# A change to a kernel

A Trainium2 kernel in raw Bass. Each change is traced through the code before it is run; then its result is given, and at the end why.

## The inputs

The reference program's inputs, by name, type and shape:

~~~text
x: float32 [16, 128, 128]
ctx_1024: float32 [16, 128, 128]
fside_BxS2_0: float32 [16, 128]
itok_BxS2_0_7: int32 [16, 128]
mask_BxS2_bf0: bool [16, 128]
L0_attn_w_qkv: float32 [128, 384]
L0_attn_w_out: float32 [128, 128]
L0_xattn_Wq: float32 [128, 128]
L0_xattn_Wk_b: float32 [8, 128, 128]
L0_xattn_Wv_b: float32 [8, 128, 128]
L0_xattn_Wo: float32 [128, 128]
L0_xattn_bo: float32 [128]
L0_ffn_in_proj_w: float32 [384, 128]
L0_ffn_in_proj_b: float32 [384]
L0_ffn_out_proj_w: float32 [128, 128]
L0_ffn_out_proj_b: float32 [128]
L0_ffn_ln1_g: float32 [128]
L0_ffn_ln1_b: float32 [128]
L0_ffn_ln2_g: float32 [128]
L0_ffn_ln2_b: float32 [128]
L0_ffn_wg: float32 [128, 8]
L0_ffn_w1: float32 [8, 128, 512]
L0_ffn_b1: float32 [8, 512]
L0_ffn_w2: float32 [8, 512, 128]
L0_ffn_b2: float32 [8, 128]
~~~

## The kernel

This version passes the check below. Parts that the changes do not touch are left out, as marked.

~~~python
import numpy as np
import concourse.bass as bass
from concourse import mybir
from contextlib import ExitStack
B, S, D = 16, 128, 128
H, HD = 16, 8
NBUCKET = 8
MH, MHD = 4, 32
E, FF = 8, 512
CAP = B * S // E
EPS = 1e-5
MASKED = float(2 ** 100)
QUADS = 4
T = 2 * B
PERIODS = range(-4, T + 6)
Y0_STATS, Y0_ROWS, Y0_TURN = 20, 21, 22
def live(t):
    return 0 <= t < T
SORT_TILES = 23
SORT_GROUP = 4
SORT_GROUPS = 6
SORT_FROM = 6
def sort_group(p):
    return p - SORT_FROM if 0 <= p - SORT_FROM < SORT_GROUPS else None
def tiles_of(i):
    return range(SORT_GROUP * i, min(SORT_GROUP * (i + 1), SORT_TILES))
def decoder_kernel(nc, x, ctx, fside, fsideT, itokT, pad, padT, w_qkv, w_out, wq, wkv, wo, bo,
# ... lines 28 to 31 left out
    ALU, ACT, AX = mybir.AluOpType, mybir.ActivationFunctionType, mybir.AxisListType
    FC = FF // 128
    nloads = [0]
    NPOS = S // B
    st = ExitStack()
    with st:
        def sb(name, shape, dt=f32):
            return st.enter_context(nc.sbuf_tensor(name, shape, dt))
        def sem(name):
            return st.enter_context(nc.semaphore(name))
        w_qkv_sb = sb("w_qkv_sb", [128, 3 * D])
        w_out_sb = sb("w_out_sb", [128, 2, D])
# ... lines 44 to 56 left out
        ident = sb("ident", [128, 128])
# ... lines 58 to 60 left out
        before = sb("before", [128, 128], bf16)
# ... lines 62 to 64 left out
        heads = sb("heads", [128, 2, QUADS])
# ... lines 66 to 89 left out
        xn = sb("xn", [128, D])
        xnT = sb("xnT", [128, S])
        kv_sb = sb("kv_sb", [128, B, 2 * D])
        mexp = sb("mexp", [128, E, D])
        qk_sb = sb("qk_sb", [128, 4, 2, S])
# ... lines 95 to 103 left out
        ofT = sb("ofT", [128, S])
        loop_room = p_sb[:, :, :, :, :].rearrange("p u j r k -> p (u j r k)")
        kTm, qTm = (loop_room[:, 1024 * i:1024 * (i + 1)].rearrange("p (u j k) -> p u j k", u=2, j=QUADS)
                    for i in range(2))
# ... lines 108 to 122 left out
        earlier = room[:, 6132:6196].rearrange("p (e f) -> p e f", e=NBUCKET)
# ... lines 124 to 145 left out
        def over_wkv(n, *dims):
            used[0] += n
            part = spare[:, used[0] - n:used[0]]
            return part.rearrange("p (a b) -> p a b", b=dims[0]) if dims else part
# ... lines 150 to 159 left out
        pick_bf = sb("pick_bf", [128, B, E], bf16)
        def kblk(rows, g, n):
            half = (kv_sb[rows, :, :].rearrange("p b n -> p (b n)"),
                    w1t_sb[rows, :, :, :].rearrange("p a b c -> p (a b c)"))[g // 8]\
                .rearrange("p (g j s) -> p g j s", g=B // 2, j=MH)
            return half[:, g % 8:g % 8 + n]
        ps = st.enter_context(nc.psum_tensor("ps", [128, 8, 512], f32))
        bank = [ps[:, i, :] for i in range(8)]
# ... lines 168 to 188 left out
        sT_done = [s["sT_0"], s["sT_1"], s["sT_2"], s["sT_3"]]
        block = st.enter_context(nc.Block())
        def bcast(v):
            return v.unsqueeze(2).broadcast_to([128, B, E])
        def group(g):
            return slice(32 * g, 32 * g + 32)
        def v_slots(t):
            pairs = vaug[:, t % 4, :, :].rearrange("p h c -> p (h c)").rearrange("p (m c) -> p m c", c=64)
            return bass.AP(pairs.tensor, pairs.offset, [list(pairs.ap[0]), [64, H // 2], [48, 2], [1, HD]])
        def keysT(t):
            return qk_sb[:, t % 4, 1, :]
        @block.sync
        def _(sp):
# ... lines 202 to 204 left out
            sp.dma_start(x_sb[:, 4:B, :], x[4:B].rearrange("b s d -> s b d")).then_inc(s["x_rest_in"], 16)
            sp.dma_start(w_out_sb[:, 0, :], w_out).then_inc(s["attn_w_in"], 16)
            sp.dma_start(ctx_sb[:, :, :], ctx.rearrange("b s d -> s b d")).then_inc(s["ctx_in"], 16)
            sp.wait_ge(s["zeros_ready"], 1)
# ... lines 209 to 214 left out
            sp.dma_start(wq_sb[:, :], wq).then_inc(s["xw_in"], 16)
            sp.dma_start(w_out_sb[:, 1, :], wo).then_inc(s["xw_in"], 16)
            sp.dma_start(bo_rows[:, :], bo.partition_broadcast(128)).then_inc(s["xw_in"], 16)
            loads = [(w1t_sb[:, :, :, :], w1t.rearrange("e (c p) d -> p e c d", p=128)),
# ... lines 219 to 230 left out
            def bucket_weights(i):
                for t in tiles_of(i):
                    e = sp.value_load(tile_bucket[0:1, t:t + 1], min_val=0, max_val=NBUCKET - 1)
                    sp.dma_start(wkv_sb[:, t % 8, :], wkv[bass.ds(e, 1), :, :].rearrange("o d n -> d (o n)"))\
                      .then_inc(wkv_in[i % 2], 16)
            def masks_to_rows(i):
                sp.wait_ge(s["xmask_ready"], 4 * i + 4)
                sp.wait_ge(s["xmaskT_ready"], 4 * i + 4)
                for a in range(2):
                    sp.dma_start(mask_rows[a, :, 4 * i:4 * i + 4, :], both_masks[:, a, 4 * i:4 * i + 4, :])\
                      .then_inc(s["masks_out"], 16)
            def masks_by_group(i):
                sp.wait_ge(s["masks_out"], 32 * i + 32)
                if i == 3:
                    for g in range(QUADS):
                        sp.wait_ge(sT_done[g], B + 4)
                for a in range(2):
                    rows = mask_rows[a, :, 4 * i:4 * i + 4, :].rearrange("(c r) b k -> r c (b k)", r=32)
                    for g in range(QUADS):
                        sp.dma_start(masks[i][group(g), a].rearrange("r c b k -> r c (b k)"), rows)\
                          .then_inc(masks_in[i], 16)
# ... lines 252 to 255 left out
            rows = ctx_sorted.rearrange("(t p) d -> p t d", p=128)
            sp.dma_start(srt[:, 0:SORT_GROUP, :], rows[:, 0:SORT_GROUP]).then_inc(s["sorted_in"], 16)
            sp.dma_start(srt[:, SORT_GROUP:SORT_TILES, :], rows[:, SORT_GROUP:]).then_inc(s["sorted_rest_in"], 16)
            for i in range(SORT_GROUPS):
                n = len(tiles_of(i))
                sp.wait_ge(s["kvs_copied"], 2 * i + 2)
                rows = kv_sorted[512 * i:512 * i + 128 * n].rearrange("(t p) n -> p t n", p=128)
                sp.dma_start(rows, kv_stage[:, i % 2, 0:n, :]).then_inc(kvs_stored[i % 2], 16)
                if i + 2 < SORT_GROUPS:
                    bucket_weights(i + 2)
# ... lines 266 to 283 left out
        def _(dve):
# ... lines 285 to 294 left out
            def negative_pick():
                dve.wait_ge(s["consts_in"], 48)
                dve.tensor_copy(negsel[:, :, :], heads[:, 1, :].unsqueeze(2).broadcast_to([128, QUADS, S]))\
                   .then_inc(s["ones_ready"], 1)
            def scale_wq():
                dve.wait_ge(s["wqkv_in"], 16)
                dve.tensor_scalar(w_qkv_sb[:, 0:D], w_qkv_sb[:, 0:D], HD ** -0.5, None, ALU.mult)\
                   .then_inc(s["wq_ready"], 1)
            def norm_stats(t):
                if t == 0:
                    dve.wait_ge(s["x_in"], 16)
                if t == 1:
                    dve.wait_ge(s["x_more_in"], 16)
                if t == 4:
                    dve.wait_ge(s["x_rest_in"], 16)
                if t >= B:
                    dve.wait_ge(s["resid_done"], t - B + 1)
                dve.bn_stats(stats[:, :], x_sb[:, t % B, :]).then_inc(s["bn_step"], 1)
            def norm_aggregate(t):
                dve.wait_ge(s["bn_step"], 2 * t + 1)
                if t >= 1:
                    dve.wait_ge(s["xn_ready"], t)
                dve.bn_aggr(mv[:, :], stats[:, :]).then_inc(s["bn_step"], 1)
            def norm_variance(t):
                dve.wait_ge(s["bn_step"], 2 * t + 2)
                if t >= 1:
                    dve.wait_ge(s["pow_done"], t)
                dve.tensor_scalar(veps[:, :], mv[:, 1:2], EPS, None, ALU.add).then_inc(s["veps_ready"], 1)
            def norm_rows(t):
                dve.wait_ge(s["pow_done"], t + 1)
                if t >= 1:
                    dve.wait_ge(s["xT_done"], t)
                dve.tensor_scalar(xn[:, :], x_sb[:, t % B, :], mv[:, 0:1], rstd[:, :],
                                  ALU.subtract, ALU.mult).then_inc(s["xn_ready"], 1)
            def spread(dst, rows):
                return dve.tensor_tensor(dst, rows.unsqueeze(1).broadcast_to([128, QUADS, S]),
                                         heads[:, 0, :].unsqueeze(2).broadcast_to([128, QUADS, S]), ALU.mult)
            def keys_by_head(t):
                if t == 0:
                    dve.wait_ge(s["consts_in"], 48)
                dve.wait_ge(s["qk_copied"], t + 1)
                if t >= 2:
                    dve.wait_ge(s["s_low"], 2 * t - 2)
                    dve.wait_ge(s["s_high"], 2 * t - 2)
                spread(kTm[:, t % 2, :, :], keysT(t)).then_inc(s["kTm_ready"], 1)
            def queries_by_head(t):
                dve.wait_ge(s["qk_copied"], t + 1)
                if t >= 2:
                    for g in range(QUADS):
                        dve.wait_ge(sT_done[g], t - 1)
                spread(qTm[:, t % 2, :, :], qk_sb[:, t % 4, 0, :]).then_inc(s["qTm_ready"], 1)
            def maxima(t):
                m4 = m_pad[:, :].rearrange("p (g c) -> p g c", c=32)
                if t >= 1:
                    dve.wait_ge(s["mT_done"], t)
                dve.wait_ge(s["s_low"], 2 * t + 2)
                dve.tensor_reduce(m4[:, 0:2, 0:QUADS], ps[:, 0:2, :].rearrange("p g (j k) -> p g j k", j=QUADS),
                                  AX.X, ALU.max).then_inc(s["max_low"], 1)
                dve.wait_ge(s["s_high"], 2 * t + 2)
                dve.tensor_reduce(m4[:, 2:4, 0:QUADS], ps[:, 2:4, :].rearrange("p g (j k) -> p g j k", j=QUADS),
                                  AX.X, ALU.max).then_inc(s["max_high"], 1)
            def divide(t):
                dve.wait_ge(s["oTT_done"], t + 1)
                o16 = bank[3][:, 0:2 * S].rearrange("p (h c) -> p h c", c=16)
                dve.reciprocal(rden[:, :], o16[:, :, HD]).then_inc(s["den_done"], 1)
                dve.wait_ge(s["den_done"], t + 1)
                if t >= 2:
                    dve.wait_ge(s["fT_done"], t - 1)
                dve.tensor_tensor(o_sb[:, t % 2, :].rearrange("p (h d) -> p h d", d=HD), o16[:, :, 0:HD],
                                  rden[:, :].unsqueeze(2).broadcast_to([128, H, HD]),
                                  ALU.mult).then_inc(s["o_ready"], 1)
            def residual(t):
                if t >= B:
                    dve.wait_ge(s["bo_added"], t - B + 1)
                dve.wait_ge(s["proj_done"], t + 1)
                rows = x_sb[:, t % B, :]
                dve.tensor_tensor(rows, rows, bank[2][:, 128:256], ALU.add).then_inc(s["resid_done"], 1)
            def bucket_hots():
                dve.wait_ge(s["sort_in"], 48)
                dve.tensor_copy(itok_f, itokT_i[:, :]).then_inc(s["sort_step"], 1)
                dve.wait_ge(s["sort_step"], 1)
                dve.tensor_tensor(hotT, itok_f.unsqueeze(2).broadcast_to([128, B, NBUCKET]),
                                  bucket_no.unsqueeze(1).broadcast_to([128, B, NBUCKET]), ALU.is_equal)\
                   .then_inc(s["counting"], 1)
                dve.wait_ge(s["counting"], 1)
                dve.tensor_reduce(over[:, :, 0], hotT.rearrange("p b e -> p e b"), AX.X, ALU.add)\
                   .then_inc(s["sort_step"], 1)
                dve.wait_ge(s["sort_step"], 2)
                dve.tensor_copy(bucket_sums, over[:, :, 0]).then_inc(s["counting"], 1)
            def bucket_slots():
                done = [2]
                def settle(ins):
                    done[0] += 1
                    ins.then_inc(s["sort_step"], 1)
                    dve.wait_ge(s["sort_step"], done[0])
                dve.wait_ge(s["counts_copied"], 1)
# ... lines 391 to 408 left out
            def pad_masks():
                dve.wait_ge(s["times_in"], 64)
                dve.tensor_scalar(negpad, pad_words[:, :, :].bitcast(mybir.dt.uint8), MASKED, -MASKED,
                                  ALU.mult, ALU.add).then_inc(s["negpad_ready"], 1)
                dve.tensor_scalar(negpadT[:, :], padT_words[:, :].bitcast(mybir.dt.uint8), MASKED, -MASKED,
                                  ALU.mult, ALU.add).then_inc(s["negpad_ready"], 1)
                dve.wait_ge(s["negpad_ready"], 2)
            def cross_masks(b):
                dve.scalar_tensor_tensor(xmask[:, b, :], tk[:, b, :], tq[:, b:b + 1], negpad[:, b, :],
                                         ALU.is_le, ALU.mult).then_inc(s["xmask_ready"], 1)
                dve.tensor_scalar(xmaskT[:, b, :], tk[:, b, :], tq[:, b:b + 1], negpadT[:, b:b + 1],
                                  ALU.is_ge, ALU.mult).then_inc(s["xmaskT_ready"], 1)
            def y0_stats(b):
                dve.wait_ge(s["resid_done"], B + b + 1)
                dve.bn_stats(st16[:, b, :], x_sb[:, b, :]).then_inc(s["st_step"], 1)
            def y0_variance(b):
                dve.wait_ge(s["st_step"], b + 1)
                dve.bn_aggr(mv16[:, b, :], st16[:, b, :]).then_inc(s["mv_step"], 1)
                dve.wait_ge(s["mv_step"], b + 1)
                dve.tensor_scalar(ve16[:, b:b + 1], mv16[:, b:b + 1, 1], EPS, None, ALU.add)\
                    .then_inc(s["ve_ready"], 1)
            def y0_rows(b):
                dve.wait_ge(s["rs_ready"], b + 1)
                dve.tensor_scalar(y0[:, b, :], x_sb[:, b, :], mv16[:, b, 0:1], rs16[:, b:b + 1],
                                  ALU.subtract, ALU.mult).then_inc(s["y0_ready"], 1)
            for p in PERIODS:
# ... lines 435 to 444 left out
                if live(p + 4) and p != -1:
                    norm_stats(p + 4)
                if live(p - 2):
                    divide(p - 2)
                if live(p + 4) and p != -1:
                    norm_aggregate(p + 4)
                    norm_variance(p + 4)
                if p == -4:
                    scale_wq()
                if live(p - 3):
                    residual(p - 3)
                if p == T:
                    dve.wait_ge(s["ffn_w_in"], 16 * nloads[0])
                    dve.tensor_scalar(inw_sb[:, 0:D], inw_sb[:, 0:D], -MHD ** -0.5, None, ALU.mult)\
                        .then_inc(s["w_ffq_ready"], 1)
                    dve.tensor_scalar(inb_col[:, 0:1], inb_col[:, 0:1], -MHD ** -0.5, None, ALU.mult)\
                        .then_inc(s["w_ffq_ready"], 1)
                if live(p + 1):
                    queries_by_head(p + 1)
                if 0 <= p - Y0_STATS < B:
                    y0_stats(p - Y0_STATS)
                if live(p + 4) and p != -1:
                    norm_rows(p + 4)
                if p == -3:
                    bucket_hots()
                if p == -2:
                    negative_pick()
                if p == -1:
                    bucket_slots()
                if 0 <= p - Y0_STATS < B:
                    y0_variance(p - Y0_STATS)
# ... lines 476 to 485 left out
            for i in range(4):
# ... lines 487 to 489 left out
                for j in range(MH - 1):
                    rows = slice(MHD * j, MHD * (j + 1))
                    dve.tensor_scalar(kblk(rows, 4 * i, 4)[:, :, j, :], quad[2 * (i % 2) + 1][rows],
                                      inb_col[rows, 1:2], None, ALU.add).then_inc(s["k_ready"], 1)
            def mha_sum(n):
                dve.wait_ge(s["f_exped"], n + 1)
                dve.tensor_reduce(dsum[:, n, :], p_sb[:, (n // 4) % 2, n % 4, :, :], AX.X, ALU.add)\
                    .then_inc(s["f_sum"], 1)
                dve.wait_ge(s["f_sum"], n + 1)
                dve.reciprocal(drec[:, n, :], dsum[:, n, :]).then_inc(s["f_drec"], 1)
# ... lines 500 to 506 left out
            def z_stats(b, k):
                dve.wait_ge(s["z_ready"], B * k + b + 1)
                dve.bn_stats(st16[:, b, :], z16[:, b, :]).then_inc(s["st_step"], 1)
            def pair_variance(b, k):
                dve.wait_ge(s["st_step"], B * (k + 1) + b + 1)
                for a in (b - 1, b):
                    dve.bn_aggr(mv16[:, a, :], st16[:, a, :]).then_inc(s["mv_step"], 1)
                dve.wait_ge(s["mv_step"], B * (k + 1) + b + 1)
                dve.tensor_scalar(ve16[:, b - 1:b + 1], mv16[:, b - 1:b + 1, 1], EPS, None, ALU.add)\
                    .then_inc(s["ve_ready"], 1)
            def z_scaled(b, k, scale):
                dve.wait_ge(s["mv_step"], B * (k + 1) + b + 1)
                dve.scalar_tensor_tensor(z16[:, b, :], z16[:, b, :], mv16[:, b, 0:1], scale, ALU.subtract, ALU.mult)\
                   .then_inc(s["w_ready"], 1)
            def z_rows(b, k, bias, dst, done):
                dve.wait_ge(s["rs_ready"], B + k * (B // 2) + b // 2 + 1)
                dve.wait_ge(s["w_ready"], B * k + b + 1)
                dve.scalar_tensor_tensor(dst[:, b, :], z16[:, b, :], rs16[:, b:b + 1], bias, ALU.mult, ALU.add)\
                   .then_inc(s[done], 1)
# ... lines 526 to 540 left out
            routed = [0]
            def route(ins):
                routed[0] += 1
                ins.then_inc(s["route_step"], 1)
                dve.wait_ge(s["route_step"], routed[0])
            logits = bank[6][:, 0:B * E].rearrange("p (b e) -> p b e", e=E)
# ... lines 547 to 562 left out
            for m in range(B + 5):
# ... lines 564 to 572 left out
                if 0 <= b < B:
                    dve.wait_ge(s["ffn_done"], b + 1)
                    dve.scalar_tensor_tensor(z16[:, b, :], bank[4 + b % 4][:, 0:D], gate[:, b:b + 1], y1[:, b, :],
                                             ALU.mult, ALU.add).then_inc(s["z_ready"], 1)
                if m >= 5:
                    z_rows(m - 5, 1, x_sb[:, m - 5, :], y0, "out_rows")
# ... lines 579 to 585 left out
        def _(pool):
            pool.wait_ge(s["ones_ready"], 2)
            def norm_power(t):
                pool.wait_ge(s["veps_ready"], t + 1)
                if t >= 1:
                    pool.wait_ge(s["xn_ready"], t)
                pool.tensor_tensor(rstd[:, :], veps[:, :], minus_half[:, :], ALU.pow)\
                    .then_inc(s["pow_done"], 1)
            def scatter_ctx(b):
                if b == 0:
                    pool.wait_ge(s["ctx_in"], 16)
                    pool.wait_ge(s["zero_rows"], 16)
                    pool.wait_ge(s["slots_ready"], 1)
                pool.indirect_dma_start(ctx_sorted[:, :], bass.IndirectOffsetOnAxis(slot_i[:, b:b + 1], 0),
                                        ctx_sb[:, b, :], None).then_inc(s["scattered"], 16)
            def gather_kv(b):
                if b == 0:
                    for done in kvs_stored:
                        pool.wait_ge(done, 8 * SORT_GROUPS)
                pool.indirect_dma_start(kv_sb[:, b, :], None, kv_sorted[:, :],
                                        bass.IndirectOffsetOnAxis(slot_i[:, b:b + 1], 0)).then_inc(kv_in[b // 2], 16)
            def v_place(t):
                pool.wait_ge(kv_in[(t - B) // 2], 32)
                pool.wait_ge(s["pv_done"], t - 2)
                pool.tensor_copy(v_slots(t), kv_sb[:, t - B, D:2 * D].rearrange("p (m w d) -> p m w d", w=2, d=HD))\
                    .then_inc(s["v_placed"], 1)
            def add_bo(t):
                if t == B:
                    pool.wait_ge(s["xw_in"], 48)
                pool.wait_ge(s["xn_ready"], t + 1)
                rows = x_sb[:, t % B, :]
                pool.tensor_tensor(rows, rows, bo_rows[:, :], ALU.add).then_inc(s["bo_added"], 1)
            def y0_power(b):
                pool.wait_ge(s["ve_ready"], b + 1)
                pool.tensor_tensor(rs16[:, b:b + 1], ve16[:, b:b + 1], half16[:, b:b + 1], ALU.pow)\
                    .then_inc(s["rs_ready"], 1)
# ... lines 622 to 644 left out
            pool.tensor_tensor(x_sb[:, :, :], x_sb[:, :, :], ln_rows[:, 3, :].unsqueeze(1).broadcast_to([128, B, D]),
                               ALU.add).then_inc(s["xb_ready"], 1)
            pool.wait_ge(s["f_xT_done"], B)
            pool.tensor_tensor(y0, y0, ob_rows[:, :].unsqueeze(1).broadcast_to([128, B, D]), ALU.add)\
# ... lines 649 to 655 left out
            def powers(k):
                for i in range(B // 2):
                    pool.wait_ge(s["ve_ready"], B + k * (B // 2) + i + 1)
                    pool.tensor_tensor(rs16[:, 2 * i:2 * i + 2], ve16[:, 2 * i:2 * i + 2], half16[:, 0:2], ALU.pow)\
                        .then_inc(s["rs_ready"], 1)
            powers(0)
            pool.wait_ge(s["crep_copied"], 1)
            pool.wait_ge(s["f_pT_done"], B)
            pool.tensor_tensor(cblk, crep[:, :].unsqueeze(1).broadcast_to([128, B, D]),
                               batchof[:, :].unsqueeze(2).broadcast_to([128, B, D]), ALU.mult)\
                                   .then_inc(s["cblk_ready"], 1)
            powers(1)
        @block.scalar
        def _(act):
            def turn_xn(t):
                act.wait_ge(s["xT_done"], t + 1)
                if t >= 4:
                    act.wait_ge(s["pv_done"], t - 3)
                if t >= 1:
                    act.wait_ge(s["qkv_done"], t)
                act.copy(xnT[:, :], bank[6 if t == 2 else 1][:, 256:384]).then_inc(s["xnT_copied"], 1)
            def turn_max(t):
                act.wait_ge(s["mT_done"], t + 1)
                if t >= 1:
                    for g in range(QUADS):
                        act.wait_ge(sT_done[g], t)
                act.copy(mT[:, :], bank[0][:, 0:128]).then_inc(s["mT_copied"], 1)
            def turn_heads(t):
                act.wait_ge(s["fT_done"], t + 1)
                if t >= 1:
                    act.wait_ge(s["proj_done"], t)
                act.copy(ofT[:, :], bank[2][:, 0:128]).then_inc(s["fT_copied"], 1)
            def exp_group(t, g):
                act.wait_ge(sT_done[g], t + 1)
                if g == 0 and t >= 2:
                    act.wait_ge(s["pv_done"], t - 1)
                act.activation(pT[:, t % 2, g, :, :], quad[4 + g], ACT.Exp).then_inc(s["exped"], 1)
            def copy_heads(t):
                act.wait_ge(s["pv_done"], t + 1)
                if t >= 2:
                    act.wait_ge(s["oTT_done"], t - 1)
                act.copy(oT[:, t % 2, :], bank[1][:, 0:2 * S]).then_inc(s["oT_copied"], 1)
            def copy_qk(t):
                act.wait_ge(s["qkv_done"], t + 1)
                if t >= 4:
                    act.wait_ge(s["qTm_ready"], t - 3)
                    act.wait_ge(s["kTm_ready"], t - 3)
                act.copy(qk_sb[:, t % 4, :, :], bank[5][:, 0:2 * S].rearrange("p (a k) -> p a k", a=2))\
                   .then_inc(s["qk_copied"], 1)
            def place_v(t):
                if t == 0:
                    act.wait_ge(s["ones_ready"], 7)
                if t >= 4:
                    act.wait_ge(s["pv_done"], t - 3)
                act.copy(v_slots(t), bank[5][:, 2 * S:3 * S].rearrange("p (m w d) -> p m w d", w=2, d=HD))\
                   .then_inc(s["v_copied"], 1)
            def copy_counts():
                act.wait_ge(s["counts_done"], 1)
                act.copy(counted, bank[7][:, 0:136]).then_inc(s["counts_copied"], 1)
            def copy_sorted(i):
                n = len(tiles_of(i))
                act.wait_ge(s["srtT_done"], i + 1)
                if i >= 1:
                    act.wait_ge(s["kvs_done"], 2 * i)
                act.copy(srtT[:, 0:n, :], quad[4][:, 0:n, :]).then_inc(s["srtT_copied"], 1)
            def kvs_copy(i):
                if i >= 2:
                    act.wait_ge(kvs_stored[i % 2], 16 * (i // 2))
                act.wait_ge(s["kvs_done"], 2 * i + 1)
                act.copy(kv_stage[:, i % 2, 0:2, :], bank[6].rearrange("p (t n) -> p t n", t=2))\
                   .then_inc(s["kvs_copied"], 1)
                act.wait_ge(s["kvs_done"], 2 * i + 2)
                n = len(tiles_of(i)) - 2
                act.copy(kv_stage[:, i % 2, 2:2 + n, :], bank[7].rearrange("p (t n) -> p t n", t=2)[:, 0:n])\
                   .then_inc(s["kvs_copied"], 1)
            def expert_copy(i):
                act.wait_ge(s["m_done"], i + 1)
                act.copy(mexp[:, 2 * i:2 * i + 2, :], quad[7][:, 0:2, :]).then_inc(s["m_copied"], 1)
            def y0T_copy(b):
                act.wait_ge(s["f_xT_done"], b + 1)
                act.copy(y0T.rearrange("p g (b j) -> p g b j", j=NPOS)[:, :, b, :],
                         bank[4][:, 0:128].rearrange("p (g j) -> p g j", j=NPOS)).then_inc(s["f_xT_copied"], 1)
            act.dma_start(ident[:, :], c_ident).then_inc(s["ident_in"], 16)
            act.dma_start(itokT_i[:, :], itokT).then_inc(s["sort_in"], 16)
            act.dma_start(sort_c[:, :], c_sort).then_inc(s["sort_in"], 16)
            act.dma_start(before[:, :], c_before).then_inc(s["sort_in"], 16)
            act.dma_start(heads[:, :, :], c_heads).then_inc(s["consts_in"], 16)
            act.dma_start(causal[:, :, :, :], c_causal).then_inc(s["consts_in"], 16)
            act.dma_start(ident_bf[:, :], c_ident_bf).then_inc(s["consts_in"], 16)
            for p in PERIODS:
                if live(p):
                    exp_group(p, 0)
                    exp_group(p, 1)
                if live(p - 1):
                    copy_heads(p - 1)
                if live(p - 3):
                    turn_heads(p - 3)
                if live(p + 3) and p != -1:
                    turn_xn(p + 3)
                if live(p + 1):
                    turn_max(p + 1)
                if sort_group(p) is not None:
                    copy_sorted(sort_group(p))
                if live(p):
                    exp_group(p, 2)
                    exp_group(p, 3)
                if live(p + 3) and p != -1:
                    copy_qk(p + 3)
                    if p + 3 < B:
                        place_v(p + 3)
                if p == -2:
                    copy_counts()
                    turn_xn(2)
                    copy_qk(2)
                    place_v(2)
                if sort_group(p) is not None:
                    kvs_copy(sort_group(p))
                if T - 3 <= p < T + 1:
                    expert_copy(p - (T - 3))
                if 0 <= p - Y0_TURN < B:
                    y0T_copy(p - Y0_TURN)
            act.wait_ge(s["ffn_w_in"], 16 * nloads[0])
            act.wait_ge(s["w_ffq_ready"], 2)
            for i in range(4):
                act.wait_ge(s["qk_done"], 2 * i + 1)
                act.activation(qT[:, 4 * i:4 * i + 4, :], quad[2 * (i % 2)], ACT.Identity, bias=inb_col[:, 0:1])\
                   .then_inc(s["qT_ready"], 1)
                rows = slice(MHD * (MH - 1), MHD * MH)
                act.wait_ge(s["qk_done"], 2 * i + 2)
                if i % 2 == 0:
                    act.wait_ge(s["kblk_zeroed"], i // 2 + 1)
                act.activation(kblk(rows, 4 * i, 4)[:, :, MH - 1, :], quad[2 * (i % 2) + 1][rows], ACT.Identity,
                               bias=inb_col[rows, 1:2]).then_inc(s["k_last_ready"], 1)
                act.wait_ge(s["v_done"], i + 1)
                act.copy(vM[:, 4 * i:4 * i + 4, :], quad[4 + i]).then_inc(s["v_ready"], 1)
            for m in range(B + 4):
                if m < B:
                    act.wait_ge(s["f_least_ready"], m + 1)
                    for r in range(QUADS):
                        ins = act.activation(p_sb[:, (m // 4) % 2, m % 4, r, :], quad[m % 4][:, r, :], ACT.Exp,
                                             bias=m_sb[:, (m // 4) % 2, m % 4, r:r + 1], scale=-1.0)
                    ins.then_inc(s["f_exped"], 1)
                n = m - 3
                if 0 <= n < B:
                    act.wait_ge(s["f_pT_done"], n + 1)
                    if n >= 8:
                        act.wait_ge(s["f_pv_done"], n - 7)
                    act.copy(pT[:, (n // 4) % 2, n % 4, :, :], quad[4 + n % 2]).then_inc(s["f_pT_copied"], 1)
                n = m - 4
                if n >= 0 and n % 4 == 3:
# ... lines 806 to 811 left out
            for b in range(B):
                act.wait_ge(s["y1T_done"], b + 1)
                act.copy(y1T[:, b, :], bank[4 + b % 2][:, 0:128]).then_inc(s["y1T_copied"], 1)
                if b in (1, 9):
                    half = b // 9
# ... lines 817 to 819 left out
                if b == 12:
                    act.wait_ge(s["crep_done"], 1)
                    act.copy(crep[:, :], bank[7][:, 0:128]).then_inc(s["crep_copied"], 1)
            act.wait_ge(s["shifted"], 1)
            act.activation(lg[:, :, :], r_a[:, :, :], ACT.Exp).then_inc(s["gexp_ready"], 1)
            act.wait_ge(s["keptT_done"], 1)
            act.copy(keptT_bf[:, :], bank[4][:, 0:128]).then_inc(s["keptT_copied"], 1)
            act.copy(keptT[:, :], bank[4][:, 0:128]).then_inc(s["keptT_copied"], 1)
        @block.tensor
        def _(pe):
            pe.wait_ge(s["ident_in"], 16)
            def turn_max(t):
                pe.wait_ge(s["max_low"], t + 1)
                pe.wait_ge(s["max_high"], t + 1)
                pe.transpose(bank[0][:, 0:128], m_pad[:, :], ident[:, :]).then_inc(s["mT_done"], 1)
            def turn_xn(t):
                pe.wait_ge(s["xn_ready"], t + 1)
                if t >= 3:
                    pe.wait_ge(s["max_low"], t - 1)
                elif t == 1:
                    pe.wait_ge(s["xnT_copied"], t)
                pe.transpose(bank[6 if t == 2 else 1][:, 256:384], xn[:, :], ident[:, :]).then_inc(s["xT_done"], 1)
            def turn_o(t):
                pe.wait_ge(s["oT_copied"], t + 1)
                pe.wait_ge(s["max_high"], min(t + 4, T))
                if t >= 1:
                    pe.wait_ge(s["o_ready"], t)
                for i in range(2):
                    mm = pe.transpose(bank[3][:, S * i:S * (i + 1)], oT[:, t % 2, S * i:S * (i + 1)], ident[:, :])
                mm.then_inc(s["oTT_done"], 1)
            def turn_heads(t):
                pe.wait_ge(s["o_ready"], t + 1)
                if t >= 1:
                    pe.wait_ge(s["resid_done"], t)
                pe.transpose(bank[2][:, 0:128], o_sb[:, t % 2, :], ident[:, :]).then_inc(s["fT_done"], 1)
            def causal_tiles(first, side):
                for c in range(QUADS):
                    for g in range(QUADS):
                        pe.matmul(quad[first + g][32 * c:32 * c + 32], ident_bf[group(g), group(g)],
                                  causal[group(g), side, c, :].unsqueeze(1).broadcast_to([32, QUADS, S]),
                                  start=True, stop=False, skip_group_check=True)
            def cross_tiles(first, side, b):
                for c in range(QUADS):
                    for g in range(QUADS):
                        pe.matmul(quad[first + g][32 * c:32 * c + 32], ident_bf[group(g), group(g)],
                                  masks[b // 4][group(g), side, c, b % 4, :].unsqueeze(1).broadcast_to([32, QUADS, S]),
                                  start=True, stop=False, skip_group_check=True)
            def scores_by_key(t):
                pe.wait_ge(s["qTm_ready"], t + 1)
                if t >= 1:
                    pe.wait_ge(s["exped"], 4 * t)
                if sort_group(t - 1) is not None:
                    pe.wait_ge(s["srtT_copied"], sort_group(t - 1) + 1)
                pe.wait_ge(s["qk_copied"], min(t + 3, T))
                pe.wait_ge(s["v_copied"], min(t + 3, B))
                if t == 0:
                    pe.wait_ge(s["counts_copied"], 1)
                if sort_group(t - 1) is not None:
                    pe.wait_ge(s["kvs_copied"], 2 * sort_group(t - 1) + 2)
                if t > T - 3:
                    pe.wait_ge(s["m_copied"], t - (T - 3))
                if t > Y0_TURN:
                    pe.wait_ge(s["f_xT_copied"], t - Y0_TURN)
                if t < B:
                    causal_tiles(4, 1)
                else:
                    cross_tiles(4, 1, t - B)
                for g in range(QUADS):
                    pe.matmul(quad[4 + g], keysT(t)[group(g)], qTm[group(g), t % 2, :, :],
                              start=False, stop=False, skip_group_check=True)
            def less_max(t):
                pe.wait_ge(s["mT_copied"], t + 1)
                if t == 0:
                    pe.wait_ge(s["ones_ready"], 8)
                for j in range(QUADS):
                    for g in range(QUADS):
                        mm = pe.matmul(quad[4 + g][:, j, :], negsel[group(g), j, :], mT[group(g), :],
                                       start=False, stop=True, skip_group_check=True)
                        if j == QUADS - 1:
                            mm.then_inc(sT_done[g], 1)
            def scores_by_query(t):
                pe.wait_ge(s["kTm_ready"], t + 1)
                if t == 0:
                    pe.wait_ge(s["consts_in"], 48)
                if t >= B:
                    pe.wait_ge(masks_in[(t - B) // 4], 128)
                for g in (0, 1, 3, 2):
                    if g == 0 and t >= 1:
                        pe.wait_ge(s["mT_copied"], t)
                    if g == 1:
                        pe.wait_ge(s["xnT_copied"], min(t + 2, T))
                        if t >= 3:
                            pe.wait_ge(s["oT_copied"], t - 2)
                    if g == 3 and t >= 4:
                        pe.wait_ge(s["o_ready"], t - 3)
                    if g == 2 and t >= 5:
                        pe.wait_ge(s["resid_done"], t - 4)
                if t < B:
                    causal_tiles(0, 0)
                else:
                    cross_tiles(0, 0, t - B)
                for g in range(QUADS):
                    pe.matmul(quad[g], qk_sb[group(g), t % 4, 0, :], kTm[group(g), t % 2, :, :],
                              start=False, stop=True, skip_group_check=True)\
                      .then_inc(s["s_low" if g < 2 else "s_high"], 1)
            def weighted_sum(t):
                pe.wait_ge(s["max_low"], min(t + 3, T))
                pe.wait_ge(s["exped"], 4 * t + 4)
                if t < B:
                    pe.wait_ge(s["v_copied"], t + 1)
                else:
                    pe.wait_ge(s["v_placed"], t - B + 1)
                if t >= 1:
                    pe.wait_ge(s["oT_copied"], t)
                for i in range(2):
                    for w in range(2):
                        for c in range(QUADS):
                            h = 8 * i + 2 * c + w
                            mm = pe.matmul(quad[1][32 * c:32 * c + 32, i, :], vaug[:, t % 4, h, :],
                                           pT[:, t % 2, h // 4, h % 4, :], start=(w == 0), stop=(w == 1),
                                           skip_group_check=True)
                mm.then_inc(s["pv_done"], 1)
            def project_qkv(t):
                pe.wait_ge(s["xnT_copied"], t + 1)
                if t >= 3:
                    pe.wait_ge(s["exped"], 4 * (t - 3) + 2)
                elif t >= 1:
                    pe.wait_ge(s["qk_copied"], t)
                    pe.wait_ge(s["v_copied"], t)
                if t % B == 0:
                    pe.wait_ge(s["wq_ready"], t // B + 1)
                if t < B:
                    for a in range(2):
                        pe.matmul(quad[5][:, a, :], w_qkv_sb[:, a * D:(a + 1) * D], xnT[:, :], start=True, stop=True)
                    mm = pe.matmul(quad[5][:, 2, :], xnT[:, :], w_qkv_sb[:, 2 * D:3 * D], start=True, stop=True)
                else:
                    pe.matmul(quad[5][:, 0, :], wq_sb[:, :], xnT[:, :], start=True, stop=True)
                    pe.wait_ge(kv_in[(t - B) // 2], 32)
                    mm = pe.transpose(quad[5][:, 1, :], kv_sb[:, t - B, 0:D], ident[:, :])
                mm.then_inc(s["qkv_done"], 1)
            def project_out(t):
                pe.wait_ge(s["fT_copied"], t + 1)
                if t == 0:
                    pe.wait_ge(s["attn_w_in"], 16)
                if t == B:
                    pe.wait_ge(s["xw_in"], 48)
                pe.matmul(bank[2][:, 128:256], ofT[:, :], w_out_sb[:, t // B, :], start=True, stop=True)\
                  .then_inc(s["proj_done"], 1)
            def count_buckets():
                pe.wait_ge(s["counting"], 2)
                pe.wait_ge(s["sort_in"], 48)
                pe.wait_ge(s["ones_ready"], 3)
                hots = hotT.rearrange("p b e -> p (b e)")
                pe.matmul(bank[7][:, 0:128], before[:, :], hots, start=True, stop=False, skip_group_check=True)
                for k in range(1, B):
                    pe.matmul(bank[7][:, k * NBUCKET:128], ones_bf[:, :], hots[:, 0:128 - k * NBUCKET],
                              start=False, stop=(k == B - 1), skip_group_check=True)
                pe.matmul(bank[7][:, 128:136], ones_bf[:, :], bucket_sums, start=True, stop=True,
                          skip_group_check=True).then_inc(s["counts_done"], 1)
            def turn_sorted(i):
                if i == 0:
                    pe.wait_ge(s["sorted_in"], 16)
                if i == 1:
                    pe.wait_ge(s["sorted_rest_in"], 16)
                pe.wait_ge(s["exped"], 4 * (i + SORT_FROM) + 1)
                for a, t in enumerate(tiles_of(i)):
                    mm = pe.transpose(quad[4][:, a, :], srt[:, t, :], ident[:, :])
                mm.then_inc(s["srtT_done"], 1)
            def sorted_kv(i, p):
                pe.wait_ge(s["srtT_copied"], i + 1)
                tiles = tiles_of(i)
                pe.wait_ge(wkv_in[i % 2], 16 * sum(len(tiles_of(n)) for n in range(i % 2, i + 1, 2)))
                for a, t in enumerate(tiles):
                    if a % 2 == 0:
                        pe.wait_ge(s["exped"], 4 * p + 3 + a // 2)
                    mm = pe.matmul(bank[6 + a // 2][:, (a % 2) * 2 * D:(a % 2 + 1) * 2 * D], srtT[:, a, :],
                                   wkv_sb[:, t % 8, :], start=True, stop=True)
                    if a % 2 or t == SORT_TILES - 1:
                        mm.then_inc(s["kvs_done"], 1)
            def experts(i, p):
                if i == 0:
                    pe.wait_ge(s["ffn_w_in"], 16 * nloads[0])
                else:
                    pe.wait_ge(s["m_copied"], i)
                pe.wait_ge(s["exped"], min(4 * p + 4, 4 * T))
                for e in range(2 * i, 2 * i + 2):
                    for c in range(FC):
                        mm = pe.matmul(quad[7][:, e % 2, :], w1t_sb[:, e, c, :], w2_sb[:, e, c, :],
                                       start=(c == 0), stop=(c == FC - 1))
                mm.then_inc(s["m_done"], 1)
            def y0T_turn(b, p):
                pe.wait_ge(s["y0_ready"], b + 1)
                pe.wait_ge(s["exped"], min(4 * p + 1, 4 * T))
                if b >= 1:
                    pe.wait_ge(s["f_xT_copied"], b)
                pe.transpose(bank[4][:, 0:128], y0[:, b, :], ident[:, :]).then_inc(s["f_xT_done"], 1)
            for p in PERIODS:
                if live(p):
                    scores_by_key(p)
                    less_max(p)
                if live(p + 3) and p != -1:
                    turn_xn(p + 3)
                if live(p - 1):
                    weighted_sum(p - 1)
                if live(p - 2):
                    turn_o(p - 2)
                if live(p - 3):
                    turn_heads(p - 3)
                if live(p + 1):
                    turn_max(p + 1)
                if sort_group(p) is not None:
                    turn_sorted(sort_group(p))
                if live(p - 3):
                    project_out(p - 3)
                if live(p + 3) and p != -1:
                    project_qkv(p + 3)
                if p == -2:
                    count_buckets()
                    turn_xn(2)
                if sort_group(p) is not None:
                    sorted_kv(sort_group(p), p)
                if T - 3 <= p < T + 1:
                    experts(p - (T - 3), p)
                if 0 <= p - Y0_TURN < B:
                    y0T_turn(p - Y0_TURN, p)
                if live(p + 2):
                    scores_by_query(p + 2)
                if p == -2:
                    project_qkv(2)
            pe.wait_ge(s["f_xT_copied"], B)
            pe.wait_ge(s["m_copied"], 4)
            pe.wait_ge(s["w_ffq_ready"], 2)
            pe.wait_ge(s["oT_copied"], T)
            pe.wait_ge(s["resid_done"], T)
            pe.wait_ge(s["o_ready"], T)
            pe.wait_ge(s["mT_copied"], T)
            pe.wait_ge(s["exped"], 4 * T)
            for i in range(4):
                if i >= 2:
# ... lines 1059 to 1061 left out
                for a in range(2):
                    pe.matmul(bank[2 * (i % 2) + a], inw_sb[:, a * D:(a + 1) * D], y0T[:, 4 * i:4 * i + 4, :],
                              start=True, stop=True).then_inc(s["qk_done"], 1)
                for g in range(4 * i, 4 * i + 4):
                    mm = pe.matmul(quad[4 + i][:, g % 4, :], y0T[:, g, :], inw_sb[:, 2 * D:3 * D],
# ... lines 1067 to 1072 left out
            for m in range(B + 4):
                if m < B:
# ... lines 1075 to 1078 left out
                    pe.matmul(quad[m % 4], qT[:, m, :], kblk(slice(0, 128), m, 1)[:, 0], start=False, stop=True,
                              skip_group_check=True).then_inc(s["f_s_done"], 1)
                n = m - 3
                if 0 <= n < B:
# ... lines 1083 to 1100 left out
            for m in range(B + 6):
# ... lines 1102 to 1120 left out
                if 0 <= b < B:
                    if b >= 2:
                        pe.wait_ge(s["y1T_copied"], b - 1)
                    pe.wait_ge(s["y1_ready"], b + 1)
                    pe.transpose(bank[4 + b % 2][:, 0:128], y1[:, b, :], ident[:, :]).then_inc(s["y1T_done"], 1)
                b = m - 6
                if b >= 0:
# ... lines 1128 to 1163 left out
def kernel(**inputs):
# ... lines 1165 to 1213 left out
    rows = _np.eye(E)[:, None, None, :] * _np.eye(E)[:, :, None, None]
    rows = _np.concatenate([rows, rows.sum(axis=1, keepdims=True)], axis=1)
# ... lines 1216 to 1218 left out
    args = {k: nc.dram_tensor(k, v.shape, _mybir.dt.from_np(v.dtype), kind="ExternalInput").ap()
            for k, v in arrays.items()}
    out = nc.dram_tensor("out", (B, S, D), _mybir.dt.float32, kind="ExternalOutput").ap()
    ctx_sorted = nc.dram_tensor("ctx_sorted", (SORT_TILES * S, D), _mybir.dt.float32, kind="Internal").ap()
    kv_sorted = nc.dram_tensor("kv_sorted", (SORT_TILES * S, 2 * D), _mybir.dt.float32, kind="Internal").ap()
    mask_rows = nc.dram_tensor("mask_rows", (2, S, B, S), _mybir.dt.bfloat16, kind="Internal").ap()
# ... lines 1225 to 1228 left out
~~~

## The check

Each version is built for the chip and then run in the instruction-level simulator with its race detector on. The run must end, and the outputs must be finite and agree with the reference within bounds. A version can fail by a data race, a semaphore race, a deadlock, NaN or inf, wrong values, a read of memory that it has not written, or a refusal by the build. The simulator fills memory that was never written with NaN and refuses most reads of bytes that still belong to an earlier tile. The race detector takes semaphore waits and drains, with what follows from them, as order. Queue order serves between TensorE's matmuls and transposes, except in the row-tile case below; on another engine it does not order a compute instruction's write after an earlier compute instruction's read, whatever the distance. It also counts as data races, when nothing orders them, two engines on one PSUM bank and 32-partition quadrant, reads included; two matmuls from different row tiles of one tiling mode into one bank and quadrant; and two Pool instructions in which different Q7 cores both read or both write the same 16 partitions, the cores being counted from each operand's start partition. A wait on an engine's compute instruction covers its earlier compute instructions. Most reads of SBUF or PSUM bytes last written under another tensor's name are refused, padding included.

## Change 1, to the kernel above

~~~diff
--- before.py
+++ after.py
@@ -337,12 +337,6 @@
                     dve.wait_ge(s["s_low"], 2 * t - 2)
                     dve.wait_ge(s["s_high"], 2 * t - 2)
                 spread(kTm[:, t % 2, :, :], keysT(t)).then_inc(s["kTm_ready"], 1)
-            def queries_by_head(t):
-                dve.wait_ge(s["qk_copied"], t + 1)
-                if t >= 2:
-                    for g in range(QUADS):
-                        dve.wait_ge(sT_done[g], t - 1)
-                spread(qTm[:, t % 2, :, :], qk_sb[:, t % 4, 0, :]).then_inc(s["qTm_ready"], 1)
             def maxima(t):
                 m4 = m_pad[:, :].rearrange("p (g c) -> p g c", c=32)
                 if t >= 1:
@@ -368,7 +362,7 @@
                     dve.wait_ge(s["bo_added"], t - B + 1)
                 dve.wait_ge(s["proj_done"], t + 1)
                 rows = x_sb[:, t % B, :]
-                dve.tensor_tensor(rows, rows, bank[2][:, 128:256], ALU.add).then_inc(s["resid_done"], 1)
+                dve.tensor_tensor(rows, rows, bank[5][:, 384:512], ALU.add).then_inc(s["resid_done"], 1)
             def bucket_hots():
                 dve.wait_ge(s["sort_in"], 48)
                 dve.tensor_copy(itok_f, itokT_i[:, :]).then_inc(s["sort_step"], 1)
@@ -459,8 +453,6 @@
                         .then_inc(s["w_ffq_ready"], 1)
                     dve.tensor_scalar(inb_col[:, 0:1], inb_col[:, 0:1], -MHD ** -0.5, None, ALU.mult)\
                         .then_inc(s["w_ffq_ready"], 1)
-                if live(p + 1):
-                    queries_by_head(p + 1)
                 if 0 <= p - Y0_STATS < B:
                     y0_stats(p - Y0_STATS)
                 if live(p + 4) and p != -1:
@@ -669,11 +661,9 @@
         def _(act):
             def turn_xn(t):
                 act.wait_ge(s["xT_done"], t + 1)
-                if t >= 4:
-                    act.wait_ge(s["pv_done"], t - 3)
                 if t >= 1:
                     act.wait_ge(s["qkv_done"], t)
-                act.copy(xnT[:, :], bank[6 if t == 2 else 1][:, 256:384]).then_inc(s["xnT_copied"], 1)
+                act.copy(xnT[:, :], bank[6 if t == 2 else 0][:, 128:256]).then_inc(s["xnT_copied"], 1)
             def turn_max(t):
                 act.wait_ge(s["mT_done"], t + 1)
                 if t >= 1:
@@ -697,11 +687,24 @@
                 act.copy(oT[:, t % 2, :], bank[1][:, 0:2 * S]).then_inc(s["oT_copied"], 1)
             def copy_qk(t):
                 act.wait_ge(s["qkv_done"], t + 1)
+                if t >= 6:
+                    act.wait_ge(s["proj_done"], t - 5)
                 if t >= 4:
                     act.wait_ge(s["qTm_ready"], t - 3)
                     act.wait_ge(s["kTm_ready"], t - 3)
                 act.copy(qk_sb[:, t % 4, :, :], bank[5][:, 0:2 * S].rearrange("p (a k) -> p a k", a=2))\
                    .then_inc(s["qk_copied"], 1)
+            def queries_by_head(t):
+                if t == 0:
+                    act.wait_ge(s["consts_in"], 48)
+                act.wait_ge(s["qk_copied"], t + 1)
+                if t >= 2:
+                    for g in range(QUADS):
+                        act.wait_ge(sT_done[g], t - 1)
+                for j in range(QUADS):
+                    ins = act.activation(qTm[:, t % 2, j, :], qk_sb[:, t % 4, 0, :], ACT.Identity,
+                                         scale=heads[:, 0, j:j + 1])
+                ins.then_inc(s["qTm_ready"], 1)
             def place_v(t):
                 if t == 0:
                     act.wait_ge(s["ones_ready"], 7)
@@ -745,13 +748,14 @@
             for p in PERIODS:
                 if live(p):
                     exp_group(p, 0)
+                if live(p + 3) and p != -1:
+                    turn_xn(p + 3)
+                if live(p):
                     exp_group(p, 1)
                 if live(p - 1):
                     copy_heads(p - 1)
                 if live(p - 3):
                     turn_heads(p - 3)
-                if live(p + 3) and p != -1:
-                    turn_xn(p + 3)
                 if live(p + 1):
                     turn_max(p + 1)
                 if sort_group(p) is not None:
@@ -770,6 +774,8 @@
                     place_v(2)
                 if sort_group(p) is not None:
                     kvs_copy(sort_group(p))
+                if live(p + 2):
+                    queries_by_head(p + 2)
                 if T - 3 <= p < T + 1:
                     expert_copy(p - (T - 3))
                 if 0 <= p - Y0_TURN < B:
@@ -831,6 +837,7 @@
             def turn_max(t):
                 pe.wait_ge(s["max_low"], t + 1)
                 pe.wait_ge(s["max_high"], t + 1)
+                pe.wait_ge(s["xnT_copied"], min(t + 3, T))
                 pe.transpose(bank[0][:, 0:128], m_pad[:, :], ident[:, :]).then_inc(s["mT_done"], 1)
             def turn_xn(t):
                 pe.wait_ge(s["xn_ready"], t + 1)
@@ -838,7 +845,7 @@
                     pe.wait_ge(s["max_low"], t - 1)
                 elif t == 1:
                     pe.wait_ge(s["xnT_copied"], t)
-                pe.transpose(bank[6 if t == 2 else 1][:, 256:384], xn[:, :], ident[:, :]).then_inc(s["xT_done"], 1)
+                pe.transpose(bank[6 if t == 2 else 0][:, 128:256], xn[:, :], ident[:, :]).then_inc(s["xT_done"], 1)
             def turn_o(t):
                 pe.wait_ge(s["oT_copied"], t + 1)
                 pe.wait_ge(s["max_high"], min(t + 4, T))
@@ -850,7 +857,7 @@
             def turn_heads(t):
                 pe.wait_ge(s["o_ready"], t + 1)
                 if t >= 1:
-                    pe.wait_ge(s["resid_done"], t)
+                    pe.wait_ge(s["fT_copied"], t)
                 pe.transpose(bank[2][:, 0:128], o_sb[:, t % 2, :], ident[:, :]).then_inc(s["fT_done"], 1)
             def causal_tiles(first, side):
                 for c in range(QUADS):
@@ -870,6 +877,8 @@
                     pe.wait_ge(s["exped"], 4 * t)
                 if sort_group(t - 1) is not None:
                     pe.wait_ge(s["srtT_copied"], sort_group(t - 1) + 1)
+                if t >= 4:
+                    pe.wait_ge(s["resid_done"], t - 3)
                 pe.wait_ge(s["qk_copied"], min(t + 3, T))
                 pe.wait_ge(s["v_copied"], min(t + 3, B))
                 if t == 0:
@@ -905,15 +914,14 @@
                     pe.wait_ge(masks_in[(t - B) // 4], 128)
                 for g in (0, 1, 3, 2):
                     if g == 0 and t >= 1:
+                        pe.wait_ge(s["xnT_copied"], min(t + 2, T))
                         pe.wait_ge(s["mT_copied"], t)
-                    if g == 1:
-                        pe.wait_ge(s["xnT_copied"], min(t + 2, T))
-                        if t >= 3:
-                            pe.wait_ge(s["oT_copied"], t - 2)
+                    if g == 1 and t >= 3:
+                        pe.wait_ge(s["oT_copied"], t - 2)
                     if g == 3 and t >= 4:
                         pe.wait_ge(s["o_ready"], t - 3)
                     if g == 2 and t >= 5:
-                        pe.wait_ge(s["resid_done"], t - 4)
+                        pe.wait_ge(s["fT_copied"], t - 4)
                 if t < B:
                     causal_tiles(0, 0)
                 else:
@@ -963,7 +971,10 @@
                     pe.wait_ge(s["attn_w_in"], 16)
                 if t == B:
                     pe.wait_ge(s["xw_in"], 48)
-                pe.matmul(bank[2][:, 128:256], ofT[:, :], w_out_sb[:, t // B, :], start=True, stop=True)\
+                pe.wait_ge(s["exped"], min(4 * t + 14, 4 * T))
+                if t >= 1:
+                    pe.wait_ge(s["resid_done"], t)
+                pe.matmul(bank[5][:, 384:512], ofT[:, :], w_out_sb[:, t // B, :], start=True, stop=True)\
                   .then_inc(s["proj_done"], 1)
             def count_buckets():
                 pe.wait_ge(s["counting"], 2)
@@ -1029,10 +1040,10 @@
                     turn_max(p + 1)
                 if sort_group(p) is not None:
                     turn_sorted(sort_group(p))
+                if live(p + 3) and p != -1:
+                    project_qkv(p + 3)
                 if live(p - 3):
                     project_out(p - 3)
-                if live(p + 3) and p != -1:
-                    project_qkv(p + 3)
                 if p == -2:
                     count_buckets()
                     turn_xn(2)
~~~

### Trace

1. Hunks in order.
- DVE `queries_by_head` is removed (qTm, qk_sb; waits on `qk_copied` and `sT_done`).
- `residual` reads `bank[5][:, 384:512]` instead of `bank[2][:, 128:256]`.
- The DVE call `queries_by_head(p + 1)` is removed.
- ACT `turn_xn` drops its `pv_done` wait and reads bank 0 (bank 6 for t = 2), columns 128:256.
- ACT `copy_qk` gains `proj_done >= t - 5` from t = 6.
- ACT gains `queries_by_head`: four activations scaled by `heads[:, 0, j:j + 1]`.
- ACT `turn_xn(p + 3)` moves between `exp_group(p, 0)` and `exp_group(p, 1)`.
- ACT calls `queries_by_head(p + 2)` after `kvs_copy`.
- PE `turn_max` gains an `xnT_copied` wait, and PE `turn_xn` writes bank 0 or 6.
- PE `turn_heads` waits on `fT_copied`, t, in place of `resid_done`.
- `scores_by_key` gains `resid_done >= t - 3`.
- `scores_by_query` rearranges its bank waits.
- `project_out` gains `exped` and `resid_done` waits and writes bank 5.
- `project_qkv` now precedes `project_out`.

2. Is the moved `queries_by_head` ordered? At p = -2 ACT runs `copy_qk(1)`, `copy_qk(2)`, then `queries_by_head(0)`, which waits for `consts_in` 48 and `qk_copied` 1. At p = 0 it runs t = 2 and waits for `sT_done[g]` 1, which comes from `less_max(0)` in PE period 0. That wait covers `scores_by_key(0)`, the reader of qTm slot 0. At p = 10, t = 12 waits for 11, which is `less_max(10)`. The last trip is p = 30, t = 31. The reader waits for `qTm_ready` t + 1, which sits on the last of the four activations. The operands are SBUF with a [128, 1] scale, and ScalarE takes a pointer scale. Closed.

3. Did the DVE lose an order it needed? The removed waits guarded qTm. `keys_by_head` keeps its own `qk_copied`, `consts_in` and `s_low`/`s_high` waits, and `norm_rows` keeps `xT_done`. The DVE call sites in lines 435 to 444 and 476 to 485 are left out, and nothing printed relied on the removed waits.

4. Does xn's move to bank 0 conflict? In period p = 10 PE `turn_xn(13)` waits for `max_low` 12, so `maxima(11)` has read bank 0. ACT's read of mT(10) ended before `scores_by_query(11)`, by `mT_copied` 11. `turn_max(11)` then waits for `xnT_copied` 14, so ACT's read of columns 128:256 is over before PE writes bank 0 again. `scores_by_query(12)` waits for `xnT_copied` 14 and `mT_copied` 12. At p = -2, `scores_by_query(0)` has no such wait, but `project_qkv(1)` before it in PE's queue waits for `xnT_copied` 2. At p = -1, `turn_max(0)` needs 3, supplied by ACT at p = -2. The line `pe.wait_ge(s["xnT_copied"], min(t + 3, T))` settles this one.

5. Bank 2 after the move holds turned heads only. `turn_heads(t)` waits for `fT_copied` t. For `scores_by_query(12)`, the occupant is `turn_heads(7)`, and `fT_copied` 8 = t - 4 covers it. DVE reads of bank 2 by `maxima` are covered by `max_high`, which `turn_o` waits for before `turn_heads`. No conflict here.

6. Is there a cycle? In period p, ACT `copy_qk(p + 3)` waits for `proj_done` p - 2, that is `project_out(p - 3)`. That needs `exped` 4(p - 3) + 14 = 4p + 2 and `fT_copied` p - 2, both earlier in ACT's period, and `resid_done` p - 3 from the preceding residual. `turn_max(p + 1)` needs `turn_xn(p + 3)`, placed before `exp_group(p, 1)`, with `qkv_done` p + 3 from the previous period. At the tail, t = 31, the bound is min(138, 128) = 128. No cycle appears.

7. Who uses bank 5 in period p = 5? PE `scores_by_key(5)` and `less_max(5)` write it, ACT `exp_group(5, 1)` reads it, PE `project_qkv(8)` writes 0:384 after `exped` 22, and PE `project_out(2)` writes 384:512 after `exped` 22. Then ACT `copy_qk(8)` reads 0:256 and `place_v(8)` reads 256:384, while DVE `residual(2)` reads 384:512. `scores_by_key(6)` waits for `resid_done` 3, `qk_copied` 9 and `v_copied` 9, so PE stays clear of both readers. PE's `project_out(2)` against ACT is ordered by `copy_qk`'s `proj_done` 3.

8. What orders ACT's reads against the DVE's read? `residual(2)` waits only for `dve.wait_ge(s["proj_done"], t + 1)`, which is 3. `copy_qk(8)` waits for `qkv_done` 9, `proj_done` 3, `qTm_ready` 5 and `kTm_ready` 5. Both are released by the same `proj_done` 3. Both operands span all 128 partitions of bank 5, so every quadrant is shared; the columns differ, but the PSUM page of the Trainium skill says that a ScalarE read and a VectorE read on one bank and quadrant collide even at disjoint columns.

9. Could an indirect path order DVE first? Before `copy_qk(8)`, ACT's other waits in period 5 are on PE: `xT_done`, `sT_done`, `pv_done`, `fT_done`, `mT_done`, `qkv_done`. All of that PE work precedes `project_out(2)`, so it cannot depend on `residual(2)`, which starts after it. `project_out(2)` itself waits for `resid_done` 2, which is `residual(1)`. The `kTm_ready` 5 wait concerns `keys_by_head(4)`, which `scores_by_query(4)` needed in period 2. No path.

10. Could DVE be held until ACT has read? Printed DVE work before `residual(2)` in its period is `norm_stats(9)`, `divide(3)`, `norm_aggregate(9)` and `norm_variance(9)`; their waits lead to `oTT_done`, `den_done`, `fT_done`, `bn_step`, `xn_ready` and `pow_done`. None rests on `copy_qk(8)`. The hidden lines might place `keys_by_head(8)` there, whose `qk_copied` 9 would cover `copy_qk(8)`. That still leaves `place_v(8)`, which runs after `copy_qk(8)` and whose `v_copied` no printed DVE line waits for. The pair stays open.

11. First trip: `project_out(0)` is at p = 3, where `copy_qk(6)` waits for `proj_done` 1 and `residual(0)` also waits for 1. The pair repeats in every period while p + 3 < T. In the old version `residual` read bank 2, where ACT's reading of turned heads was separated by `fT_copied` before the projection and by `resid_done` before the next turn. The moved read lost such a separation.

12. Weighing: ordering of PE against ACT and of PE against DVE on bank 5 is complete, deadlock is not seen, and the arithmetic is unchanged. The fault met first is the read of bank 5 by DVE `residual(0)` against ACT `copy_qk(6)` and `place_v(6)` in period 3, two engines in one bank and quadrant with no order either way. The forecast is a data race reported as a PSUM bank conflict.

Verdict before the run: it fails with a data race (chance of passing: 5 in 100).

### Result

The version failed with a data race.

~~~text
PsumBankConflict: PSUM bank conflict (core 0): Activation READ(ps) and the earlier DVE READ(ps) both use PSUM bank 5, partitions 0-31, and nothing orders them: the earlier instruction is DVE instruction #79 and engine Activation is only synchronized with DVE instructions through #72.
Prior Instruction I-677 : DVE TensorTensor wait:S[proj_done]>=1 out=[dt.float32@x_sb_set:[[2048, 128], [1, 128]]] in=[dt.float32@x_sb_set:[[2048, 128], [1, 128]], dt.float32@ps_set+2944:[[4096, 128], [1, 128]]] op=AluOpType.add  update:S[resid_done]++1
Current Instruction I-2679 : ACT TensorCopy wait:S[kTm_ready]>=3 out=[dt.float32@qk_sb_set+512:[[1024, 128], [1, 256]]] in=[dt.float32@ps_set+2560:[[4096, 128], [1, 256]]]  update:S[qk_copied]++1
~~~

## Trying a fix

Steps 8 to 12 found this: `residual(0)`, I-677, and `copy_qk(6)`, I-2679, share bank 5 after `proj_done` 1. Making `residual` wait for both ACT copies orders every pair, `place_v(6)` included; an ACT wait on `resid_done` would also serve but depend on hidden DVE placement.

~~~diff
--- before.py
+++ after.py
@@ -362,4 +362,6 @@
                     dve.wait_ge(s["bo_added"], t - B + 1)
                 dve.wait_ge(s["proj_done"], t + 1)
+                dve.wait_ge(s["qk_copied"], min(t + 7, T))
+                dve.wait_ge(s["v_copied"], min(t + 7, B))
                 rows = x_sb[:, t % B, :]
                 dve.tensor_tensor(rows, rows, bank[5][:, 384:512], ALU.add).then_inc(s["resid_done"], 1)
~~~

In period p the counts t + 7 name `copy_qk(p + 3)` and `place_v(p + 3)`, and the minima hold at the tails. The next ACT read of bank 5 follows `scores_by_key(p + 1)`, which waits for `resid_done` p - 2. The copies need only DVE work printed or forced before `residual(p - 3)`, so no cycle is expected. The remaining risk is an order elsewhere that rested on the removed DVE waits in left-out lines. Chance of passing: 82 in 100.

The patched version passed the check.

The run confirms that the patched version passes the check; it was not run on a chip. The patch cures the fault with real order: DVE reads bank 5 only after both ACT copies. It gives up the overlap of `residual` with those copies and holds later DVE work behind them. While t + 7 <= B, `v_copied` alone would order both; no run tested either wait alone. The remark on an ACT wait rests on left-out lines.

## Why change 1 failed

The PSUM page of the Trainium skill and the check's text give the rule: two engines on one bank and quadrant need an order even when both only read. Before the change, `residual` read `bank[2][:, 128:256]`, a bank that `copy_qk` and `place_v` never touch.

A chip would likely be harmed when the reads overlap: the PSUM page reports that ScalarE and VectorE reads at disjoint columns raise `PSUM_COLLISION` and mostly return wrong data.

The trace in hindsight. Step 8 decided it: both readers of bank 5 are released by the same `proj_done`. Step 11 named the reported pair.

Step 2 is false in "The last trip is p = 30, t = 31": the call is `if live(p + 2): queries_by_head(p + 2)`, so t = 31 falls at p = 29. Nothing hung on it. Step 5 goes too far in "holds turned heads only": `maxima` still reads scores from bank 2, as the same step then says. Step 9's list of ACT's waits leaves out `oTT_done` 3 in `copy_heads(4)` and `proj_done` 2 in `turn_heads(2)`; both are PE work before `project_out(2)`, so its conclusion stands.

Steps 3 and 10 touched left-out lines. The doubt in step 10, whether a hidden `keys_by_head` might hold DVE until ACT has read, is settled for `copy_qk(6)` by "nothing orders them". The `place_v` pair is not named in the message; it is likely also unordered in the failing version. In the patched version the `v_copied` wait orders it while `place_v` still runs.

To carry over. When a matmul result moves into another PSUM bank, list every engine that reads or writes that bank and check that each two accesses from different engines that share a 32-partition quadrant are ordered, reads included: two readers on different engines that both wait on the producer's semaphore are ordered after it but not with each other.
